# A change to a kernel

A Trainium2 kernel in raw Bass for eight cores. Each change is traced through the code before it is run; then its result is given, and at the end why.

## The inputs

From the reference program:

~~~python
kernel_name = 'mk_seq_postln_d1_jaxref_1024_752de4'
def setup_inputs(seed: int = 0):
    np.random.seed(seed)
    _w = jnp.asarray
    def _L0_attn_setup():
        import jax, jax.numpy as jnp
        import numpy as np
        D_MODEL = 1024
        B, S = (4, 4096)
        def _linear_scan(x_scan, a):
            def combine(l, r):
                al, xl = l
                ar, xr = r
                return (al * ar, ar * xl + xr)
            _, h = jax.lax.associative_scan(combine, (a, x_scan), axis=1)
            return h
        key = jax.random.key(seed)
        ks = jax.random.split(key, 4)
        scale = 1.0 / np.sqrt(D_MODEL)
        return {'x': jax.random.normal(ks[0], (B, S, D_MODEL), dtype=jnp.float32), 'Wg': jax.random.normal(ks[1], (D_MODEL, D_MODEL), dtype=jnp.float32) * scale, 'bg': jnp.zeros((D_MODEL,), dtype=jnp.float32), 'Wv': jax.random.normal(ks[2], (D_MODEL, D_MODEL), dtype=jnp.float32) * scale, 'bv': jnp.zeros((D_MODEL,), dtype=jnp.float32), 'Wd': jax.random.normal(ks[3], (D_MODEL, D_MODEL), dtype=jnp.float32) * scale, 'bd': jnp.ones((D_MODEL,), dtype=jnp.float32)}
    _L0_attn_in = _L0_attn_setup()
    def _L0_ffn_setup():
        import jax, jax.numpy as jnp
        import numpy as np
        DIM = 1024
        def _reference_tuple_inner(x, W_r, W_k, W_v, mu_r, mu_k):
            B, T, C = x.shape
            x_prev = jnp.concatenate([jnp.zeros((B, 1, C), x.dtype), x[:, :-1, :]], axis=1)
            xr = mu_r * x + (1.0 - mu_r) * x_prev
            xk = mu_k * x + (1.0 - mu_k) * x_prev
            r = jax.nn.sigmoid(jnp.einsum('btc,dc->btd', xr, W_r))
            k = jnp.einsum('btc,dc->btd', xk, W_k)
            k_act = jnp.square(jax.nn.relu(k))
            out = r * jnp.einsum('btc,dc->btd', k_act, W_v)
            new_state = x[:, -1, :]
            return (out, new_state)
        key = jax.random.key(seed)
        ks = jax.random.split(key, 6)
        B, T, C = (8, 2048, DIM)
        x = jax.random.normal(ks[0], (B, T, C), dtype=jnp.float32)
        s = 1.0 / np.sqrt(C)
        W_r = jax.random.uniform(ks[1], (C, C), jnp.float32, -s, s)
        W_k = jax.random.uniform(ks[2], (C, C), jnp.float32, -s, s)
        W_v = jax.random.uniform(ks[3], (C, C), jnp.float32, -s, s)
        mu_r = jax.random.uniform(ks[4], (C,), jnp.float32)
        mu_k = jax.random.uniform(ks[5], (C,), jnp.float32)
        return {'x': x, 'W_r': W_r, 'W_k': W_k, 'W_v': W_v, 'mu_r': mu_r, 'mu_k': mu_k}
    _L0_ffn_in = _L0_ffn_setup()
    _d = {
        "L0_attn_x": _L0_attn_in["x"],
        "L0_attn_Wg": _L0_attn_in["Wg"],
        "L0_attn_bg": _L0_attn_in["bg"],
        "L0_attn_Wv": _L0_attn_in["Wv"],
        "L0_attn_bv": _L0_attn_in["bv"],
        "L0_attn_Wd": _L0_attn_in["Wd"],
        "L0_attn_bd": _L0_attn_in["bd"],
        "L0_ffn_W_r": _L0_ffn_in["W_r"],
        "L0_ffn_W_k": _L0_ffn_in["W_k"],
        "L0_ffn_W_v": _L0_ffn_in["W_v"],
        "L0_ffn_mu_r": _L0_ffn_in["mu_r"],
        "L0_ffn_mu_k": _L0_ffn_in["mu_k"],
    }
    _x0 = _d["L0_attn_x"]
    _d["L0_attn_x"] = jax.random.normal(jax.random.fold_in(jax.random.key(seed), 1), (8, 4096, 1024), dtype=_x0.dtype)
    del _x0
    return _d
~~~

## The kernel

This version passes the check below. Parts that the changes do not touch are left out, as marked.

~~~python
import contextlib
import numpy as np
import concourse.bass as bass
import concourse.mybir as mybir
from concourse.bass_utils import run_bass_kernel_spmd
F32 = mybir.dt.float32
BF16 = mybir.dt.bfloat16
AF = mybir.ActivationFunctionType
ALU = mybir.AluOpType
D = 1024
NB = 8
T = 8
N = 512
SEQ = T * N
EPS = 1e-5
LAST = T - 1
H = N // 2
UNITS = [(t, k) for t in range(T) for k in range(NB)]
UIDX = {tk: u for u, tk in enumerate(UNITS)}
NU = len(UNITS)
NSLOT = NU + NB * T
END = NSLOT
STAT_AT = {t: 8 * t + 11 for t in range(T)}
STAT_AT.update({T + t: NU + 8 * t + (11 if t < T - 2 else 10) for t in range(T - 1)})
Q_STATS = {s: q for q, s in STAT_AT.items()}
Q_FIRST = {s + 1: q for q, s in STAT_AT.items()}
Q_SECOND = {s + 2: q for q, s in STAT_AT.items()}
Q_THIRD = {s + 3: q for q, s in STAT_AT.items()}
Q_FOURTH = {s + 4: q for q, s in STAT_AT.items()}
SUM_AT = {}
SQ_AT = {}
# ... lines 32 to 51 left out
MIX_AT = {}
# ... lines 53 to 56 left out
W_AT = {20 + 3 * i: (i // 4, i % 4) for i in range(12)}
ZUSE = {t: (t % 2, t // 2 + 1) for t in range(T)}
def build_nc():
    nc = bass.Bass("TRN2", target_bir_lowering=False)
    xt = nc.dram_tensor("xt", [T, 2, 128, 4 * N], F32, kind="ExternalInput").ap()
    wg_d = nc.dram_tensor("wg", [NB, 128, 1024], F32, kind="ExternalInput").ap()
    wv_d = nc.dram_tensor("wv", [NB, 128, 1024], F32, kind="ExternalInput").ap()
    wd_d = nc.dram_tensor("wd", [NB, 128, 1024], F32, kind="ExternalInput").ap()
    wr_d = nc.dram_tensor("wr", [NB, 128, 1024], F32, kind="ExternalInput").ap()
    wk_d = nc.dram_tensor("wk", [NB, 128, 1024], F32, kind="ExternalInput").ap()
    wo_d = nc.dram_tensor("wvf", [NB, 128, 1024], F32, kind="ExternalInput").ap()
    bpk_d = nc.dram_tensor("bpk", [128, 40], F32, kind="ExternalInput").ap()
    yt = nc.dram_tensor("yt", [T, 128, NB * N], F32, kind="ExternalOutput").ap()
    y1d = nc.dram_tensor("y1d", [128, NB * SEQ], F32, kind="Internal").ap()
    y1d3 = y1d.rearrange("p (k n) -> p k n", k=NB)
    es = contextlib.ExitStack()
    with es:
        def sb(name, shape, dt, stack=es):
            return stack.enter_context(nc.sbuf_tensor(name, shape, dt))
# ... lines 76 to 85 left out
        zs = sb("zs", [128, 4 * N], BF16)
        zq = sb("zq", [128, 4 * N], F32)
        acc = sb("acc", [128, 2 * N], F32)
        zqs = sb("zqs", [128, N], BF16)
        var = sb("var", [128, N], F32)
        bpk = sb("bpk_s", [128, 40], F32)
        ones = sb("ones", [128, 128], BF16)
        carry = sb("carry", [128, NB], F32)
        eps = sb("eps", [128, 1], F32)
        part_a = contextlib.ExitStack()
        wgb = sb("wgb", [128, 8192], BF16, part_a)
        wvb = sb("wvb", [128, 8192], BF16, part_a)
        wdb = sb("wdb", [128, 8192], BF16, part_a)
        xres = sb("xres", [128, 4 * N], F32, part_a)
        sg = sb("sg", [128, 2 * N], F32, part_a)
        aa = sb("aa", [128, 2 * N], F32, part_a)
        part_a.close()
        rb = [sb("r0", [128, NB * N], F32), sb("r1", [128, NB * N], F32)]
        kab = [sb("kab0", [128, NB * N], BF16), sb("kab1", [128, NB * N], BF16)]
# ... lines 105 to 107 left out
        bank = [es.enter_context(nc.psum_tensor(f"b{i}", [128, N], F32)) for i in range(6)]
        psm = es.enter_context(nc.psum_tensor("psm", [128, N], F32))
        psq = es.enter_context(nc.psum_tensor("psq", [128, N], F32))
        def sem(name):
            return es.enter_context(nc.semaphore(name))
# ... lines 113 to 121 left out
        s_yo = [[sem(f"y{i}_out{h}") for h in range(2)] for i in range(2)]
        s_trio, s_grp, s_stat = sem("trio"), sem("grp"), sem("stat")
        s_sg, s_tv, s_sd = sem("sg_done"), sem("tv_done"), sem("sd_done")
        s_msq, s_rs, s_zq = sem("msq"), sem("rs"), sem("zq_done")
        s_rl, s_kab, s_r = sem("rl_done"), sem("kab_done"), sem("r_done")
        s_xs, s_scan, s_var, s_sub, s_app = sem("xs"), sem("scan"), sem("var_done"), sem("sub"), sem("app")
        s_myk, s_myr, s_xk, s_xr, s_om = sem("muy_k"), sem("muy_r"), sem("xk_mix"), sem("xr_mix"), sem("om")
        s_aff, s_car, s_z, s_zs, s_res = sem("aff"), sem("car"), sem("z_add"), sem("zs_done"), sem("res_add")
        s_rend, s_zsv, s_end_st, s_end_sq = sem("res_end"), sem("zs_end"), sem("end_stat"), sem("end_msq")
        s_end_var, s_end_ln, s_end_rs = sem("end_var"), sem("end_ln"), sem("end_rs")
        s_end_sub, s_end_app, s_end_out = sem("end_sub"), sem("end_app"), sem("end_out")
        s_omu, s_zero = sem("omu"), sem("y1_zero")
        s_add1, s_add2, s_add3, s_zqs = sem("sq_add1"), sem("sq_add2"), sem("sq_add3"), sem("zqs_done")
        block = es.enter_context(nc.Block())
        zqb = zq[:, :].bitcast(BF16)
        xf = y1a[:, 0:NB * N]
        y1buf = [y1a, z0]
        xk = [xra, xbf[1]]
        xr = [xbf[0], xrb]
        xin = [xbf[0], xbf[1], xra]
        def blk(t, k):
            return t[:, k * N:(k + 1) * N]
        def ring(t, i, n):
            return t[:, (i % n) * N:(i % n + 1) * N]
        def zcols(q, lo, hi):
            if q >= T:
                return rb[(q - T) % 2][:, lo * N:hi * N]
            return (z0, z1)[ZUSE[q][0]][:, lo * N:hi * N]
        def z3(q, h):
            return zcols(q, 4 * h, 4 * h + 4).rearrange("p (k n) -> p k n", k=4)
        def y1now(t, k):
            return y1buf[t % 2][:, k * (N + 1) + 1:(k + 1) * (N + 1)]
        def half1(k, h):
            first = k * (N + 1) + 1 + h * H
            return y1buf[LAST % 2][:, first:first + H]
        def y1prev(t, k):
            return y1buf[t % 2][:, k * (N + 1):k * (N + 1) + N]
        rend = rb[LAST % 2]
        endv = var
        pm = (psm, bank[(24 * LAST + 32) % 6])
        pq = (psq, bank[(24 * LAST + 33) % 6])
        def cols(h):
            return slice(h * H, (h + 1) * H)
        def half(t, k, h):
            return t[:, k * N + h * H:k * N + (h + 1) * H]
        def halves(t, k, n, h):
            return t[:, k * N:(k + n) * N].rearrange("p (k n) -> p k n", k=n)[:, :, h * H:(h + 1) * H]
        def over4(t):
            return bass.AP(t, 0, [[N, 128], [0, 4], [1, H]])
        mean4 = bass.AP(psm, 0, [[N, 128], [0, 4], [1, N]])
        rstd4 = bass.AP(psq, 0, [[N, 128], [0, 4], [1, N]])
        def wt(w, k, kc):
            return w[:, (k * 8 + kc) * 128:(k * 8 + kc + 1) * 128]
        @block.sync
        def _(sp):
            for k in range(NB):
                sp.dma_start(out=blk(xf, k), in_=xt[0, k // 4][:, (k % 4) * N:(k % 4 + 1) * N]).then_inc(s_xf[k], 16)
            sp.dma_start(out=bpk[:, :], in_=bpk_d).then_inc(s_bpk, 16)
            def load_res(u):
                t, k = UNITS[u]
                sp.wait_ge(s_z, u - 3 if u >= 12 else u - 7)
                sp.dma_start(out=ring(xres, u, 4), in_=xt[t, k // 4][:, (k % 4) * N:(k % 4 + 1) * N]).then_inc(s_xres[u % 4], 16)
            def load_y1(t, k):
                b, n = ZUSE[t]
                sp.wait_ge(s_st[b][k // 4], 16 * n)
                if t == 0:
                    sp.wait_ge(s_zero, 1)
                    sp.dma_start(out=y1now(0, k), in_=y1d3[:, k, 0:N]).then_inc(s_y1[k], 16)
                    return
                b, n = ZUSE[t - 1]
                sp.wait_ge(s_st[b][k // 4], 16 * n)
                if t == 1:
                    sp.wait_ge(s_st[0][0], 16 * ZUSE[6][1])
                    sp.wait_ge(s_st[0][1], 16 * ZUSE[6][1])
                else:
                    sp.wait_ge(s_res, 8 * (t - 2) + k + 1)
                sp.dma_start(out=y1buf[t % 2][:, k * (N + 1):(k + 1) * (N + 1)],
                             in_=y1d3[:, k, t * N - 1:(t + 1) * N]).then_inc(s_y1[k], 16)
            def store(q, h):
                sp.wait_ge(s_app, 2 * q + h + 1)
                if q < T:
                    sp.dma_start(out=y1d3[:, 4 * h:4 * h + 4, q * N:(q + 1) * N],
                                 in_=z3(q, h)).then_inc(s_st[ZUSE[q][0]][h], 16)
                else:
                    sp.dma_start(out=yt[q - T][:, 4 * h * N:(4 * h + 4) * N],
                                 in_=zcols(q, 4 * h, 4 * h + 4)).then_inc(s_yo[(q - T) % 2][h], 16)
            for s in range(END):
                if 8 <= s + 3 < NU:
                    load_res(s + 3)
                if s in Q_THIRD:
                    store(Q_THIRD[s], 0)
                if s in Q_FOURTH:
                    store(Q_FOURTH[s], 1)
                if s == 44:
                    for k in range(NB):
                        load_y1(0, k)
                if s == NU - 1:
                    for k in range(NB):
                        load_y1(1, k)
                if s >= NU + 7:
                    t, j = (s - NU - 7) // 8 + 2, (s - NU - 7) % 8
                    if t < T and j < 3:
                        for k in ((0, 1), (2, 3, 4), (5, 6, 7))[j]:
                            load_y1(t, k)
            yl = yt[LAST].rearrange("p (k n) -> p k n", k=NB)
            for h in range(2):
                for j in range(2):
                    sp.wait_ge(s_end_app, 2 * h + j + 1)
                    sp.dma_start(out=yl[:, 4 * j:4 * j + 4, cols(h)],
                                 in_=halves(rend, 4 * j, 4, h)).then_inc(s_end_out, 16)
            for i in range(2):
                for h in range(2):
                    sp.wait_ge(s_yo[i][h], 16 * (T // 2 - i))
            sp.wait_ge(s_end_out, 64)
        @block.gpsimd
        def _(g):
            def load_x(t, h):
                if t >= 3:
                    last = UIDX[(t - 3, NB - 1)]
                    g.wait_ge(s_trio, 3 * last + 3)
                g.dma_start(out=xin[t % 3][:, 4 * h * N:(4 * h + 4) * N], in_=xt[t, h]).then_inc(s_xbf[t % 3], 16)
            def load_wa(k):
                cols = slice(k * 1024, (k + 1) * 1024)
                g.dma_start(out=wgb[:, cols], in_=wg_d[k]).then_inc(s_wa[k][0], 16)
                g.dma_start(out=wvb[:, cols], in_=wv_d[k]).then_inc(s_wa[k][1], 16)
                g.dma_start(out=wdb[:, cols], in_=wd_d[k]).then_inc(s_wa[k][2], 16)
            load_wa(0)
            g.wait_ge(s_xf[4], 16)
            for k in range(1, 4):
                load_wa(k)
            def affine(u):
                g.wait_ge(s_sd, u + 1)
                g.tensor_scalar(out=ring(aa, u, 2), in0=ring(aa, u, 2), scalar1=0.998, scalar2=0.001,
                                op0=ALU.mult, op1=ALU.add).then_inc(s_aff, 1)
            def z_add(u):
                t, k = UNITS[u]
                g.wait_ge(s_scan, u + 1)
                zb = zcols(t, k, k + 1)
                g.tensor_copy(out=carry[:, k:k + 1], in_=zb[:, N - 1:N]).then_inc(s_car, 1)
                g.wait_ge(s_car, u + 1)
                if t == 0:
                    residual = blk(xf, k)
                else:
                    g.wait_ge(s_xres[u % 4], 16 * (u // 4 - 1))
                    residual = ring(xres, u, 4)
                g.tensor_tensor(out=zb, in0=zb, in1=residual, op=ALU.add).then_inc(s_z, 1)
            def pair_sum(q, k):
                if q < T:
                    g.wait_ge(s_z, UIDX[(q, 4 + k)] + 1)
                else:
                    g.wait_ge(s_res, 8 * (q - T) + 4 + k + 1)
                if q >= 1:
                    g.wait_ge(s_stat, q)
                g.tensor_tensor(out=blk(zs, k), in0=zcols(q, k, k + 1), in1=zcols(q, 4 + k, 5 + k),
                                op=ALU.add).then_inc(s_zs, 1)
            def res_add(t, k):
                g.wait_ge(s_om, 8 * t + k + 1)
                zb = blk(rb[t % 2], k)
                g.tensor_tensor(out=zb, in0=zb, in1=y1now(t, k), op=ALU.add).then_inc(s_res, 1)
            for s in range(END):
                if s < NU:
# ... lines 283 to 298 left out
                if s == 12:
                    g.wait_ge(s_z, 8)
                    g.memset(bass.AP(y1a, 0, [[NB * (N + 1), 128], [N + 1, NB]]), 0.0).then_inc(s_zero, 1)
                if s in W_AT:
                    of, c = W_AT[s]
                    cols_c = slice(c * 2048, (c + 1) * 2048)
                    if of == 0:
                        g.dma_start(out=wrb[:, cols_c].rearrange("p (k n) -> p k n", k=2), in_=wr_d[2 * c:2 * c + 2].rearrange("k p n -> p k n")).then_inc(s_wr, 16)
                    elif of == 1:
                        g.dma_start(out=wob[:, cols_c].rearrange("p (k n) -> p k n", k=2), in_=wo_d[2 * c:2 * c + 2].rearrange("k p n -> p k n")).then_inc(s_wo, 16)
                    else:
                        g.dma_start(out=wkb[:, cols_c].rearrange("p (k n) -> p k n", k=2), in_=wk_d[2 * c:2 * c + 2].rearrange("k p n -> p k n")).then_inc(s_wk, 16)
            def res_half(j):
                h, k = j // 8, j % 8
                g.wait_ge(s_om, 8 * LAST + j + 1)
                zb = half(rend, k, h)
                g.tensor_tensor(out=zb, in0=zb, in1=half1(k, h), op=ALU.add).then_inc(s_res, 1)
            def pair_half(h, k):
                g.wait_ge(s_res, 8 * LAST + 8 * h + 4 + k + 1)
                g.tensor_tensor(out=half(zs, k, h), in0=half(rend, k, h), in1=half(rend, 4 + k, h),
                                op=ALU.add).then_inc(s_zs, 1)
            for h in range(2):
                for k in range(NB - h):
                    res_half(8 * h + k)
                    if h == 1 and 4 <= k < 6:
                        pair_half(h, k - 4)
        @block.scalar
        def _(a):
            a.wait_ge(s_bpk, 16)
            a.wait_ge(s_const, 4)
            def evac(u):
                t, k = UNITS[u]
                b = 3 * (u % 2)
                if u >= 2:
                    a.wait_ge(s_scan, u - 1)
                a.wait_ge(s_trio, 3 * u + 1)
# ... lines 335 to 342 left out
            def square(q, p):
                if q < T:
                    a.wait_ge(s_z, UIDX[(q, 2 * p + 1)] + 1)
                else:
                    a.wait_ge(s_res, 8 * (q - T) + 2 * p + 2)
                if p >= 2:
                    a.wait_ge(s_add1, q + 1)
                elif q >= 1:
                    a.wait_ge(s_zqs, q)
                a.activation(out=zq[:, (p % 2) * 2 * N:(p % 2 + 1) * 2 * N], in_=zcols(q, 2 * p, 2 * p + 2),
                             func=AF.Square).then_inc(s_zq, 1)
            def square_mean(q):
                a.wait_ge(s_stat, q + 1)
                a.activation(out=var[:, :], in_=psm[:, :], func=AF.Square).then_inc(s_msq, 1)
            def rstd(q):
                a.wait_ge(s_var, q + 1)
                a.activation(out=var[:, :], in_=var[:, :], func=AF.Ln, bias=eps[:, 0:1]).then_inc(s_msq, 1)
                a.wait_ge(s_msq, 2 * q + 2)
                a.activation(out=psq[:, :], in_=var[:, :], func=AF.Exp, scale=-0.5).then_inc(s_rs, 1)
            def relu(n):
                t, k = n // 8, n % 8
                gidx = 24 * t + k
                a.wait_ge(s_grp, gidx + 1)
                if n >= 2:
                    a.wait_ge(s_kab, n - 1)
                else:
                    a.wait_ge(s_scan, NU)
                a.activation(out=ring(rl, n, 2), in_=bank[gidx % 6][:, :], func=AF.Relu).then_inc(s_rl, 1)
            def relu_square(n):
                t, k = n // 8, n % 8
                a.wait_ge(s_rl, n + 1)
                if t >= 2:
                    a.wait_ge(s_grp, 24 * (t - 2) + 24)
                a.activation(out=blk(kab[t % 2], k), in_=ring(rl, n, 2), func=AF.Square).then_inc(s_kab, 1)
            def gate(n):
                t, k = n // 8, n % 8
                gidx = 24 * t + 8 + k
                a.wait_ge(s_grp, gidx + 1)
                if t >= 2:
                    a.wait_ge(s_yo[t % 2][k // 4], 16 * (t // 2))
                a.activation(out=blk(rb[t % 2], k), in_=bank[gidx % 6][:, :], func=AF.Sigmoid).then_inc(s_r, 1)
            def muy_k(t, k):
                a.wait_ge(s_y1[k], 16 * (t + 1))
                if t == 1 and k < 2:
                    a.wait_ge(s_xr, 8)
                elif 8 * t + k >= 2:
                    a.wait_ge(s_xk, 8 * t + k - 1)
                a.activation(out=ring(muy, k, 2), in_=y1now(t, k), func=AF.Copy,
                             scale=bpk[:, 32 + k:33 + k]).then_inc(s_myk, 1)
            def muy_r(t, k):
                a.wait_ge(s_y1[k], 16 * (t + 1))
                if t == 0 and k < 2:
                    a.wait_ge(s_xk, 8)
                elif t == 1 and k < 2:
                    a.wait_ge(s_scan, NU)
                else:
                    a.wait_ge(s_xr, 8 * t + k - 1)
                a.activation(out=ring(muy2 if t else muy, k, 2), in_=y1now(t, k), func=AF.Copy,
                             scale=bpk[:, 24 + k:25 + k]).then_inc(s_myr, 1)
            for s in range(END):
                if s in Q_FIRST:
# ... lines 404 to 419 left out
                if NU - 15 <= s < NU - 7:
                    muy_k(0, s - NU + 15)
                if NU - 7 <= s < NU + 1:
                    muy_r(0, s - NU + 7)
                for t, k in MIX_AT.get(s, ()):
                    muy_k(t, k)
                    muy_r(t, k)
                if s in Q_FIRST:
                    rstd(Q_FIRST[s])
            def square_half(h, k, n, added, count):
                a.wait_ge(added, count)
                if h == 0 and k == 0:
                    a.wait_ge(s_stat, 2 * T - 1)
                a.activation(out=halves(zqb, k, n, h), in_=halves(rend, k, n, h), func=AF.Square).then_inc(s_zq, 1)
            def statistics(h):
                a.wait_ge(s_end_st, h + 1)
                a.activation(out=endv[:, cols(h)], in_=pm[h][:, 0:H], func=AF.Square).then_inc(s_end_sq, 1)
                a.wait_ge(s_end_var, h + 1)
                a.activation(out=endv[:, cols(h)], in_=endv[:, cols(h)], func=AF.Ln,
                             bias=eps[:, 0:1]).then_inc(s_end_ln, 1)
                a.wait_ge(s_end_ln, h + 1)
                a.activation(out=pq[h][:, 0:H], in_=endv[:, cols(h)], func=AF.Exp,
                             scale=-0.5).then_inc(s_end_rs, 1)
            for k in range(0, NB, 2):
                square_half(0, k, 2, s_res, 8 * LAST + k + 2)
            statistics(0)
            for k in range(0, 6, 2):
                square_half(1, k, 2, s_res, 8 * LAST + 8 + k + 2)
            square_half(1, 6, 1, s_res, 8 * LAST + 8 + 7)
            square_half(1, 7, 1, s_rend, 1)
            statistics(1)
        @block.vector
        def _(v):
            v.memset(ones[:, :], 1.0 / D).then_inc(s_const, 1)
            v.memset(zs[:, 0:N], 0.0).then_inc(s_const, 1)
            v.memset(carry[:, :], 0.0).then_inc(s_const, 1)
            v.memset(eps[:, :], EPS).then_inc(s_const, 1)
            for k in range(NB):
                v.wait_ge(s_xf[k], 16)
                v.tensor_copy(out=blk(xbf[0], k), in_=blk(xf, k)).then_inc(s_xc, 1)
            v.wait_ge(s_bpk, 16)
            v.wait_ge(s_const, 4)
            v.tensor_scalar(out=omu[:, :], in0=bpk[:, 24:40], scalar1=-1.0, scalar2=1.0,
                            op0=ALU.mult, op1=ALU.add).then_inc(s_omu, 1)
            v.wait_ge(s_omu, 1)
            def product(u):
                b = 3 * (u % 2)
                v.wait_ge(s_sg, u + 1)
                v.wait_ge(s_tv, u + 1)
                v.tensor_tensor(out=ring(sg, u, 2), in0=ring(sg, u, 2), in1=bank[b + 1][:, :],
                                op=ALU.mult).then_inc(s_xs, 1)
            def scan(u):
                t, k = UNITS[u]
                v.wait_ge(s_aff, u + 1)
                v.wait_ge(s_xs, u + 1)
                if t >= 1:
                    v.wait_ge(s_car, UIDX[(t - 1, k)] + 1)
                b, n = ZUSE[t]
                if n >= 2:
                    v.wait_ge(s_st[b][k // 4], 16 * (n - 1))
                v.tensor_tensor_scan(out=zcols(t, k, k + 1), data0=ring(aa, u, 2), data1=ring(sg, u, 2),
                                     initial=carry[:, k:k + 1], op0=ALU.mult, op1=ALU.add).then_inc(s_scan, 1)
            def variance(q):
                v.wait_ge(s_msq, 2 * q + 1)
                v.tensor_tensor(out=var[:, :], in0=psq[:, :], in1=var[:, :],
                                op=ALU.subtract).then_inc(s_var, 1)
            def centre(q, h):
                v.wait_ge(s_zs, 4 * q + 4)
                v.wait_ge(s_zq, 4 * q + 4)
                v.tensor_tensor(out=z3(q, h), in0=z3(q, h), in1=mean4, op=ALU.subtract).then_inc(s_sub, 1)
            def scale(q, h):
                v.wait_ge(s_rs, q + 1)
                v.wait_ge(s_sub, 2 * q + h + 1)
                v.tensor_tensor(out=z3(q, h), in0=z3(q, h), in1=rstd4, op=ALU.mult).then_inc(s_app, 1)
            def add_first(q):
                v.wait_ge(s_zq, 4 * q + 2)
                v.tensor_tensor(out=acc[:, :], in0=zq[:, 0:2 * N], in1=zq[:, 2 * N:4 * N],
                                op=ALU.add).then_inc(s_add1, 1)
            def add_second(q):
                v.wait_ge(s_zq, 4 * q + 4)
                v.tensor_tensor(out=zq[:, 0:2 * N], in0=zq[:, 0:2 * N], in1=zq[:, 2 * N:4 * N],
                                op=ALU.add).then_inc(s_add2, 1)
            def add_third(q):
                v.wait_ge(s_add2, q + 1)
                v.tensor_tensor(out=acc[:, :], in0=acc[:, :], in1=zq[:, 0:2 * N], op=ALU.add).then_inc(s_add3, 1)
                v.wait_ge(s_add3, q + 1)
                if q >= 1:
                    v.wait_ge(s_stat, q)
                v.tensor_tensor(out=zqs[:, :], in0=acc[:, 0:N], in1=acc[:, N:2 * N],
                                op=ALU.add).then_inc(s_zqs, 1)
            def mix_k(t, k):
                v.wait_ge(s_myk, 8 * t + k + 1)
                if t == 0:
                    v.wait_ge(s_zero, 1)
                if t < 2:
                    v.wait_ge(s_trio, 3 * UIDX[((5, 7)[t], NB - 1)] + 3)
                else:
                    v.wait_ge(s_grp, 24 * (t - 2) + 8)
                v.scalar_tensor_tensor(out=blk(xk[t % 2], k), in0=y1prev(t, k), scalar=omu[:, 8 + k:9 + k],
                                       in1=ring(muy, k, 2), op0=ALU.mult, op1=ALU.add).then_inc(s_xk, 1)
            def mix_r(t, k):
                v.wait_ge(s_myr, 8 * t + k + 1)
                if t == 0:
                    v.wait_ge(s_trio, 3 * UIDX[(6, NB - 1)] + 3)
                elif t == 1:
                    v.wait_ge(s_z, NU)
                else:
                    v.wait_ge(s_grp, 24 * (t - 2) + 16)
                v.scalar_tensor_tensor(out=blk(xr[t % 2], k), in0=y1prev(t, k), scalar=omu[:, k:k + 1],
                                       in1=ring(muy2 if t else muy, k, 2), op0=ALU.mult,
                                       op1=ALU.add).then_inc(s_xr, 1)
            def gated(t, k):
                gidx = 24 * t + 16 + k
                v.wait_ge(s_r, 8 * t + k + 1)
                v.wait_ge(s_grp, gidx + 1)
                zb = blk(rb[t % 2], k)
                v.tensor_tensor(out=zb, in0=zb, in1=bank[gidx % 6][:, :], op=ALU.mult).then_inc(s_om, 1)
            for s in range(END):
                if s in ADD1_AT and s < NU + 8:
# ... lines 539 to 569 left out
                if NU - 7 <= s < NU + 1:
                    mix_r(0, s - NU + 7)
                for t, k in MIX_AT.get(s, ()):
                    mix_k(t, k)
                    mix_r(t, k)
            def gated_half(j):
                h, k = j // 8, j % 8
                v.wait_ge(s_r, 8 * LAST + k + 1)
                v.wait_ge(s_grp, 24 * LAST + 16 + j + 1)
                zb = half(rend, k, h)
                v.tensor_tensor(out=zb, in0=zb, in1=bank[(24 * LAST + 16 + j) % 6][:, 0:H],
                                op=ALU.mult).then_inc(s_om, 1)
            def variance_half(h):
                v.wait_ge(s_end_sq, h + 1)
                v.tensor_tensor(out=endv[:, cols(h)], in0=pq[h][:, 0:H], in1=endv[:, cols(h)],
                                op=ALU.subtract).then_inc(s_end_var, 1)
            def centre_half(h, j):
                zb = halves(rend, 4 * j, 4, h)
                v.tensor_tensor(out=zb, in0=zb, in1=over4(pm[h]), op=ALU.subtract).then_inc(s_end_sub, 1)
            def scale_half(h, j):
                v.wait_ge(s_end_rs, h + 1)
                v.wait_ge(s_end_sub, 2 * h + j + 1)
                zb = halves(rend, 4 * j, 4, h)
                v.tensor_tensor(out=zb, in0=zb, in1=over4(pq[h]), op=ALU.mult).then_inc(s_end_app, 1)
            def pair_first(k):
                v.wait_ge(s_res, 8 * LAST + 4 + k + 1)
                if k == 0:
                    v.wait_ge(s_stat, 2 * T - 1)
                v.tensor_tensor(out=half(zs, k, 0), in0=half(rend, k, 0), in1=half(rend, 4 + k, 0),
                                op=ALU.add).then_inc(s_zsv, 1)
            for j in range(6):
                gated_half(j)
            for j in range(6, 10):
                gated_half(j)
                pair_first(j - 6)
            gated_half(10)
            variance_half(0)
            gated_half(11)
            centre_half(0, 0)
            gated_half(12)
            centre_half(0, 1)
            gated_half(13)
            scale_half(0, 0)
            gated_half(14)
            gated_half(15)
            v.wait_ge(s_om, 8 * LAST + 16)
            v.tensor_tensor(out=half(rend, 7, 1), in0=half(rend, 7, 1), in1=half1(7, 1),
                            op=ALU.add).then_inc(s_rend, 1)
            v.wait_ge(s_res, 8 * LAST + 15)
            v.tensor_tensor(out=half(zs, 2, 1), in0=half(rend, 2, 1), in1=half(rend, 6, 1),
                            op=ALU.add).then_inc(s_zsv, 1)
            v.wait_ge(s_rend, 1)
            v.tensor_tensor(out=half(zs, 3, 1), in0=half(rend, 3, 1), in1=half(rend, 7, 1),
                            op=ALU.add).then_inc(s_zsv, 1)
            scale_half(0, 1)
            variance_half(1)
            centre_half(1, 0)
            centre_half(1, 1)
            scale_half(1, 0)
            scale_half(1, 1)
        @block.tensor
        def _(p):
            p.wait_ge(s_const, 4)
            for _ in range(36):
                p.matmul(out=psm[:, :], lhsT=ones[:, :], rhs=zs[:, 0:N], start=True, stop=True)
            def trio(u):
                t, k = UNITS[u]
                b = 3 * (u % 2)
                if u == 0:
# ... lines 639 to 659 left out
            def group(t, i):
# ... lines 661 to 663 left out
                if old < 0:
                    u = NU - 2 + gidx // 3
                    p.wait_ge((s_sg, s_xs, s_sd)[gidx % 3], u + 1)
                else:
                    p.wait_ge((s_rl, s_r, s_om)[old % 24 // 8], 8 * (old // 24) + old % 8 + 1)
                w = (wkb, wrb, wob)[kind]
                rhs = (xk[t % 2], xr[t % 2], kab[t % 2])[kind]
# ... lines 671 to 682 left out
            def stats(q):
                if q >= 1:
                    p.wait_ge(s_app, 2 * q)
                for k in range(4):
                    p.wait_ge(s_zs, 4 * q + k + 1)
                    p.matmul(out=psm[:, :], lhsT=ones[:, :], rhs=blk(zs, k), start=(k == 0), stop=(k == 3))
                p.wait_ge(s_zqs, q + 1)
                p.matmul(out=psq[:, :], lhsT=ones[:, :], rhs=zqs[:, :], start=True, stop=True).then_inc(s_stat, 1)
            for s in range(END):
# ... lines 692 to 700 left out
            def out_half(j):
                h, k = j // 8, j % 8
                gidx = 24 * LAST + 16 + j
                if j < 6:
                    p.wait_ge(s_r, 8 * LAST + j + 3)
                else:
                    p.wait_ge(s_om, 8 * LAST + j - 5)
                for kc in range(NB):
                    if j == 0:
                        p.wait_ge(s_kab, 8 * LAST + kc + 1)
                    mm = p.matmul(out=bank[gidx % 6][:, 0:H], lhsT=wt(wob, k, kc), rhs=half(kab[LAST % 2], kc, h),
                                  start=(kc == 0), stop=(kc == NB - 1))
                mm.then_inc(s_grp, 1)
            def stat_half(h):
                if h == 0:
                    p.wait_ge(s_app, 2 * (2 * T - 1))
                else:
                    p.wait_ge(s_om, 8 * LAST + 12)
                sums = 4 * (2 * T - 1)
                for k in range(NB - 2 * h):
                    p.wait_ge(s_zq, sums + 4 * h + k // 2 + 1)
                    p.matmul(out=pq[h][:, 0:H], lhsT=ones[:, :], rhs=half(zqb, k, h), start=(k == 0),
                             stop=(k == NB - 1))
                for k in range(4):
                    if h == 0:
                        p.wait_ge(s_zsv, k + 1)
                    elif k < 2:
                        p.wait_ge(s_zs, sums + k + 1)
                    else:
                        p.wait_ge(s_zsv, 4 + k - 1)
                    mm = p.matmul(out=pm[h][:, 0:H], lhsT=ones[:, :], rhs=half(zs, k, h), start=(k == 0),
                                  stop=(k == 3))
                for k in range(NB - 2 * h, NB):
                    p.wait_ge(s_zq, sums + 4 + k - 2)
                    mm = p.matmul(out=pq[h][:, 0:H], lhsT=ones[:, :], rhs=half(zqb, k, h), start=False,
                                  stop=(k == NB - 1))
                mm.then_inc(s_end_st, 1)
            for j in range(11):
                out_half(j)
# ... lines 740 to 744 left out
def slab_lin(w):
    return np.ascontiguousarray(
        np.asarray(w, np.float32).reshape(8, 128, 8, 128)
        .transpose(2, 1, 0, 3).reshape(NB, 128, 1024))
def kernel(L0_attn_x, L0_attn_Wg, L0_attn_bg, L0_attn_Wv, L0_attn_bv, L0_attn_Wd,
           L0_attn_bd, L0_ffn_W_r, L0_ffn_W_k, L0_ffn_W_v, L0_ffn_mu_r, L0_ffn_mu_k):
    x = np.asarray(L0_attn_x, dtype=np.float32)
    B = x.shape[0]
# ... lines 753 to 765 left out
    in_maps = []
    for b in range(B):
        m = dict(shared)
        m["xt"] = np.ascontiguousarray(
            x[b].reshape(T, N, 2, 4, 128).transpose(0, 2, 4, 3, 1)).reshape(T, 2, 128, 4 * N)
        in_maps.append(m)
    res = run_bass_kernel_spmd(nc, in_maps, core_ids=list(range(B)))
    out = np.empty((B, SEQ, D), dtype=np.float32)
    for b in range(B):
        out[b] = np.asarray(res.results[b]["yt"]).reshape(T, 128, NB, N).transpose(0, 3, 2, 1).reshape(SEQ, D)
    return out
~~~

## The check

Each version is built for the chip and then run in the instruction-level simulator with its race detector on. The run must end, and the outputs must be finite and agree with the reference within bounds. A version can fail by a data race, a semaphore race, a deadlock, NaN or inf, wrong values, a read of memory that it has not written, or a refusal by the build. The simulator fills memory that was never written with NaN and refuses most reads of bytes that still belong to an earlier tile. The race detector takes semaphore waits and drains, with what follows from them, as order. Queue order serves between TensorE's matmuls and transposes, except in the row-tile case below; on another engine it does not order a compute instruction's write after an earlier compute instruction's read, whatever the distance. It also counts as data races, when nothing orders them, two engines on one PSUM bank and 32-partition quadrant, reads included; two matmuls from different row tiles of one tiling mode into one bank and quadrant; and two Pool instructions in which different Q7 cores both read or both write the same 16 partitions, the cores being counted from each operand's start partition. A wait on an engine's compute instruction covers its earlier compute instructions. Most reads of SBUF or PSUM bytes last written under another tensor's name are refused, padding included.

## Change 1, to the kernel above

~~~diff
--- before.py
+++ after.py
@@ -92,6 +92,7 @@
         ones = sb("ones", [128, 128], BF16)
         carry = sb("carry", [128, NB], F32)
         eps = sb("eps", [128, 1], F32)
+        warm = sb("warm", [128, 1], F32)
         part_a = contextlib.ExitStack()
         wgb = sb("wgb", [128, 8192], BF16, part_a)
         wvb = sb("wvb", [128, 8192], BF16, part_a)
@@ -130,6 +131,8 @@
         s_rend, s_zsv, s_end_st, s_end_sq = sem("res_end"), sem("zs_end"), sem("end_stat"), sem("end_msq")
         s_end_var, s_end_ln, s_end_rs = sem("end_var"), sem("end_ln"), sem("end_rs")
         s_end_sub, s_end_app, s_end_out = sem("end_sub"), sem("end_app"), sem("end_out")
+        s_end_mc, s_end_rc = sem("end_mean_copy"), sem("end_rs_copy")
+        s_end_subg, s_end_appg, s_end_outg = sem("end_sub_g"), sem("end_app_g"), sem("end_out_g")
         s_omu, s_zero = sem("omu"), sem("y1_zero")
         s_add1, s_add2, s_add3, s_zqs = sem("sq_add1"), sem("sq_add2"), sem("sq_add3"), sem("zqs_done")
         block = es.enter_context(nc.Block())
@@ -166,8 +169,14 @@
             return t[:, k * N + h * H:k * N + (h + 1) * H]
         def halves(t, k, n, h):
             return t[:, k * N:(k + n) * N].rearrange("p (k n) -> p k n", k=n)[:, :, h * H:(h + 1) * H]
-        def over4(t):
-            return bass.AP(t, 0, [[N, 128], [0, 4], [1, H]])
+        def rhalf(k, n, h):
+            return rend[:, h * 4 * N + k * H:h * 4 * N + (k + n) * H]
+        def rblocks(k, n, h):
+            return rhalf(k, n, h).rearrange("p (k n) -> p k n", k=n)
+        def over(t, n):
+            return bass.AP(t, 0, [[N, 128], [0, n], [1, H]])
+        def over_acc(first, n):
+            return bass.AP(acc, first, [[2 * N, 128], [0, n], [1, H]])
         mean4 = bass.AP(psm, 0, [[N, 128], [0, 4], [1, N]])
         rstd4 = bass.AP(psq, 0, [[N, 128], [0, 4], [1, N]])
         def wt(w, k, kc):
@@ -223,16 +232,21 @@
                     if t < T and j < 3:
                         for k in ((0, 1), (2, 3, 4), (5, 6, 7))[j]:
                             load_y1(t, k)
-            yl = yt[LAST].rearrange("p (k n) -> p k n", k=NB)
-            for h in range(2):
-                for j in range(2):
-                    sp.wait_ge(s_end_app, 2 * h + j + 1)
-                    sp.dma_start(out=yl[:, 4 * j:4 * j + 4, cols(h)],
-                                 in_=halves(rend, 4 * j, 4, h)).then_inc(s_end_out, 16)
+            def store_end(h, lo, hi, count):
+                first = h * 4 * N + lo * H
+                sp.wait_ge(s_end_app, count)
+                sp.dma_start(out=yt[LAST][:, first:first + (hi - lo) * H],
+                             in_=rhalf(lo, hi - lo, h)).then_inc(s_end_out, 16)
+            store_end(0, 0, 2, 1)
+            store_end(0, 2, 4, 2)
+            store_end(0, 4, 6, 3)
+            store_end(1, 0, 2, 4)
+            store_end(1, 2, 5, 5)
             for i in range(2):
                 for h in range(2):
                     sp.wait_ge(s_yo[i][h], 16 * (T // 2 - i))
-            sp.wait_ge(s_end_out, 64)
+            sp.wait_ge(s_end_out, 5 * 16)
+            sp.wait_ge(s_end_outg, 2 * 16)
         @block.gpsimd
         def _(g):
             def load_x(t, h):
@@ -311,17 +325,28 @@
             def res_half(j):
                 h, k = j // 8, j % 8
                 g.wait_ge(s_om, 8 * LAST + j + 1)
-                zb = half(rend, k, h)
-                g.tensor_tensor(out=zb, in0=zb, in1=half1(k, h), op=ALU.add).then_inc(s_res, 1)
+                g.tensor_tensor(out=rhalf(k, 1, h), in0=rhalf(k, 1, h), in1=half1(k, h),
+                                op=ALU.add).then_inc(s_res, 1)
             def pair_half(h, k):
                 g.wait_ge(s_res, 8 * LAST + 8 * h + 4 + k + 1)
-                g.tensor_tensor(out=half(zs, k, h), in0=half(rend, k, h), in1=half(rend, 4 + k, h),
+                g.tensor_tensor(out=half(zs, k, h), in0=rhalf(k, 1, h), in1=rhalf(4 + k, 1, h),
                                 op=ALU.add).then_inc(s_zs, 1)
+            def apply_pool(h, lo, n):
+                g.wait_ge(s_end_st, h + 1)
+                g.wait_ge(s_end_mc, h + 1)
+                g.tensor_tensor(out=rblocks(lo, n, h), in0=rblocks(lo, n, h), in1=over_acc(h * H, n),
+                                op=ALU.subtract).then_inc(s_end_subg, 1)
+                g.wait_ge(s_end_rc, h + 1)
+                g.wait_ge(s_end_subg, h + 1)
+                g.tensor_tensor(out=rblocks(lo, n, h), in0=rblocks(lo, n, h), in1=over_acc(N + h * H, n),
+                                op=ALU.mult).then_inc(s_end_appg, 1)
             for h in range(2):
                 for k in range(NB - h):
                     res_half(8 * h + k)
-                    if h == 1 and 4 <= k < 6:
+                    if h == 1 and 4 <= k:
                         pair_half(h, k - 4)
+            apply_pool(0, 6, 2)
+            apply_pool(1, 5, 3)
         @block.scalar
         def _(a):
             a.wait_ge(s_bpk, 16)
@@ -378,6 +403,13 @@
                 t, k = n // 8, n % 8
                 gidx = 24 * t + 8 + k
                 a.wait_ge(s_grp, gidx + 1)
+                if t == LAST:
+                    a.wait_ge(s_yo[t % 2][0], 16 * (t // 2))
+                    a.wait_ge(s_yo[t % 2][1], 16 * (t // 2))
+                    a.activation(out=rend[:, :].rearrange("p (h k n) -> p h k n", h=2, k=NB)[:, :, k, :],
+                                 in_=bank[gidx % 6][:, :].rearrange("p (h n) -> p h n", h=2),
+                                 func=AF.Sigmoid).then_inc(s_r, 1)
+                    return
                 if t >= 2:
                     a.wait_ge(s_yo[t % 2][k // 4], 16 * (t // 2))
                 a.activation(out=blk(rb[t % 2], k), in_=bank[gidx % 6][:, :], func=AF.Sigmoid).then_inc(s_r, 1)
@@ -426,20 +458,25 @@
                     muy_r(t, k)
                 if s in Q_FIRST:
                     rstd(Q_FIRST[s])
+            a.activation(out=warm[:, :], in_=eps[:, :], func=AF.Ln)
             def square_half(h, k, n, added, count):
                 a.wait_ge(added, count)
                 if h == 0 and k == 0:
                     a.wait_ge(s_stat, 2 * T - 1)
-                a.activation(out=halves(zqb, k, n, h), in_=halves(rend, k, n, h), func=AF.Square).then_inc(s_zq, 1)
+                a.activation(out=halves(zqb, k, n, h), in_=rblocks(k, n, h), func=AF.Square).then_inc(s_zq, 1)
             def statistics(h):
                 a.wait_ge(s_end_st, h + 1)
-                a.activation(out=endv[:, cols(h)], in_=pm[h][:, 0:H], func=AF.Square).then_inc(s_end_sq, 1)
+                if h == 0:
+                    a.wait_ge(s_zqs, 2 * T - 1)
+                a.activation(out=acc[:, h * H:(h + 1) * H], in_=pm[h][:, 0:H], func=AF.Copy).then_inc(s_end_mc, 1)
                 a.wait_ge(s_end_var, h + 1)
                 a.activation(out=endv[:, cols(h)], in_=endv[:, cols(h)], func=AF.Ln,
                              bias=eps[:, 0:1]).then_inc(s_end_ln, 1)
                 a.wait_ge(s_end_ln, h + 1)
                 a.activation(out=pq[h][:, 0:H], in_=endv[:, cols(h)], func=AF.Exp,
                              scale=-0.5).then_inc(s_end_rs, 1)
+                a.activation(out=acc[:, N + h * H:N + (h + 1) * H], in_=endv[:, cols(h)], func=AF.Exp,
+                             scale=-0.5).then_inc(s_end_rc, 1)
             for k in range(0, NB, 2):
                 square_half(0, k, 2, s_res, 8 * LAST + k + 2)
             statistics(0)
@@ -448,6 +485,10 @@
             square_half(1, 6, 1, s_res, 8 * LAST + 8 + 7)
             square_half(1, 7, 1, s_rend, 1)
             statistics(1)
+            for h, lo in ((0, 6), (1, 5)):
+                a.wait_ge(s_end_appg, h + 1)
+                a.dma_start(out=yt[LAST][:, h * 4 * N + lo * H:(h + 1) * 4 * N],
+                            in_=rhalf(lo, NB - lo, h)).then_inc(s_end_outg, 16)
         @block.vector
         def _(v):
             v.memset(ones[:, :], 1.0 / D).then_inc(s_const, 1)
@@ -576,26 +617,33 @@
                 h, k = j // 8, j % 8
                 v.wait_ge(s_r, 8 * LAST + k + 1)
                 v.wait_ge(s_grp, 24 * LAST + 16 + j + 1)
-                zb = half(rend, k, h)
-                v.tensor_tensor(out=zb, in0=zb, in1=bank[(24 * LAST + 16 + j) % 6][:, 0:H],
+                v.tensor_tensor(out=rhalf(k, 1, h), in0=rhalf(k, 1, h), in1=bank[(24 * LAST + 16 + j) % 6][:, 0:H],
                                 op=ALU.mult).then_inc(s_om, 1)
             def variance_half(h):
-                v.wait_ge(s_end_sq, h + 1)
+                v.wait_ge(s_end_st, h + 1)
+                if h == 0:
+                    v.wait_ge(s_rs, 2 * T - 1)
+                v.tensor_copy(out=endv[:, cols(h)], in_=pm[h][:, 0:H]).then_inc(s_end_sq, 1)
+                v.wait_ge(s_end_sq, 2 * h + 1)
+                v.tensor_tensor(out=endv[:, cols(h)], in0=endv[:, cols(h)], in1=endv[:, cols(h)],
+                                op=ALU.mult).then_inc(s_end_sq, 1)
+                v.wait_ge(s_end_sq, 2 * h + 2)
                 v.tensor_tensor(out=endv[:, cols(h)], in0=pq[h][:, 0:H], in1=endv[:, cols(h)],
                                 op=ALU.subtract).then_inc(s_end_var, 1)
-            def centre_half(h, j):
-                zb = halves(rend, 4 * j, 4, h)
-                v.tensor_tensor(out=zb, in0=zb, in1=over4(pm[h]), op=ALU.subtract).then_inc(s_end_sub, 1)
-            def scale_half(h, j):
+            def centre_half(h, lo, n):
+                v.wait_ge(s_end_st, h + 1)
+                v.tensor_tensor(out=rblocks(lo, n, h), in0=rblocks(lo, n, h), in1=over(pm[h], n),
+                                op=ALU.subtract).then_inc(s_end_sub, 1)
+            def scale_half(h, lo, n, count):
                 v.wait_ge(s_end_rs, h + 1)
-                v.wait_ge(s_end_sub, 2 * h + j + 1)
-                zb = halves(rend, 4 * j, 4, h)
-                v.tensor_tensor(out=zb, in0=zb, in1=over4(pq[h]), op=ALU.mult).then_inc(s_end_app, 1)
+                v.wait_ge(s_end_sub, count)
+                v.tensor_tensor(out=rblocks(lo, n, h), in0=rblocks(lo, n, h), in1=over(pq[h], n),
+                                op=ALU.mult).then_inc(s_end_app, 1)
             def pair_first(k):
                 v.wait_ge(s_res, 8 * LAST + 4 + k + 1)
                 if k == 0:
                     v.wait_ge(s_stat, 2 * T - 1)
-                v.tensor_tensor(out=half(zs, k, 0), in0=half(rend, k, 0), in1=half(rend, 4 + k, 0),
+                v.tensor_tensor(out=half(zs, k, 0), in0=rhalf(k, 1, 0), in1=rhalf(4 + k, 1, 0),
                                 op=ALU.add).then_inc(s_zsv, 1)
             for j in range(6):
                 gated_half(j)
@@ -605,28 +653,27 @@
             gated_half(10)
             variance_half(0)
             gated_half(11)
-            centre_half(0, 0)
+            centre_half(0, 0, 2)
             gated_half(12)
-            centre_half(0, 1)
+            centre_half(0, 2, 2)
             gated_half(13)
-            scale_half(0, 0)
+            scale_half(0, 0, 2, 1)
             gated_half(14)
             gated_half(15)
             v.wait_ge(s_om, 8 * LAST + 16)
-            v.tensor_tensor(out=half(rend, 7, 1), in0=half(rend, 7, 1), in1=half1(7, 1),
+            v.tensor_tensor(out=rhalf(7, 1, 1), in0=rhalf(7, 1, 1), in1=half1(7, 1),
                             op=ALU.add).then_inc(s_rend, 1)
-            v.wait_ge(s_res, 8 * LAST + 15)
-            v.tensor_tensor(out=half(zs, 2, 1), in0=half(rend, 2, 1), in1=half(rend, 6, 1),
+            v.wait_ge(s_rend, 1)
+            v.tensor_tensor(out=half(zs, 3, 1), in0=rhalf(3, 1, 1), in1=rhalf(7, 1, 1),
                             op=ALU.add).then_inc(s_zsv, 1)
-            v.wait_ge(s_rend, 1)
-            v.tensor_tensor(out=half(zs, 3, 1), in0=half(rend, 3, 1), in1=half(rend, 7, 1),
-                            op=ALU.add).then_inc(s_zsv, 1)
-            scale_half(0, 1)
+            scale_half(0, 2, 2, 2)
             variance_half(1)
-            centre_half(1, 0)
-            centre_half(1, 1)
-            scale_half(1, 0)
-            scale_half(1, 1)
+            centre_half(1, 0, 2)
+            centre_half(0, 4, 2)
+            centre_half(1, 2, 3)
+            scale_half(0, 4, 2, 4)
+            scale_half(1, 0, 2, 3)
+            scale_half(1, 2, 3, 5)
         @block.tensor
         def _(p):
             p.wait_ge(s_const, 4)
@@ -724,10 +771,10 @@
                 for k in range(4):
                     if h == 0:
                         p.wait_ge(s_zsv, k + 1)
-                    elif k < 2:
+                    elif k < 3:
                         p.wait_ge(s_zs, sums + k + 1)
                     else:
-                        p.wait_ge(s_zsv, 4 + k - 1)
+                        p.wait_ge(s_zsv, 5)
                     mm = p.matmul(out=pm[h][:, 0:H], lhsT=ones[:, :], rhs=half(zs, k, h), start=(k == 0),
                                   stop=(k == 3))
                 for k in range(NB - 2 * h, NB):
@@ -772,5 +819,7 @@
     res = run_bass_kernel_spmd(nc, in_maps, core_ids=list(range(B)))
     out = np.empty((B, SEQ, D), dtype=np.float32)
     for b in range(B):
-        out[b] = np.asarray(res.results[b]["yt"]).reshape(T, 128, NB, N).transpose(0, 3, 2, 1).reshape(SEQ, D)
+        y = np.asarray(res.results[b]["yt"])
+        out[b, :LAST * N] = y[:LAST].reshape(LAST, 128, NB, N).transpose(0, 3, 2, 1).reshape(LAST * N, D)
+        out[b, LAST * N:] = y[LAST].reshape(128, 2, NB, H).transpose(1, 3, 2, 0).reshape(N, D)
     return out
~~~

### Trace

1. The hunks in order.
 - `warm` is a new [128,1] F32 SBUF tensor, and five semaphores are added (`s_end_mc`, `s_end_rc`, `s_end_subg`, `s_end_appg`, `s_end_outg`).
 - `over4` becomes `over`; `rhalf`, `rblocks` and `over_acc` are new, and `rend` is laid out half first.
 - sync: five `store_end` stores replace four.
 - gpsimd: `res_half` and `pair_half` use `rhalf`, `pair_half` runs for k=4..6, and two `apply_pool` calls are added.
 - scalar: `gate` has a LAST branch, a `warm` Ln is added, `statistics` copies the mean and a second rstd to `acc`, and two DMAs are added.
 - vector: `variance_half` squares the mean itself, the centre/scale pieces are smaller, and one pair add moves away.
 - tensor: the waits in `stat_half` change. Host: the last tile is decoded in a new order.

2. Layout of `rend`. H=256 and N=512, so `rhalf(k,1,h)` starts at 2048h+256k. For (0,0) it covers 0:256, for (3,1) 2816:3072, and for (7,1) 3840:4096, the end of the tensor. The gate writes `"p (h k n) -> p h k n", h=2, k=NB` at index k, which is columns 256k and 2048+256k, the same two places. Both operands of that activation have shape [128,2,256]. `rblocks(5,3,1)` gives [128,3,256], the same shape as `over_acc(H,3)`, which reads `acc` 256:512 with row step 1024 = 2N.

3. Does the gate overwrite data that is still being stored? Block k now spans parts of both old store halves. The branch waits `s_yo[1][0]` and `s_yo[1][1]` for 16*(7//2)=48. Tiles t=1, 3 and 5 each add 16 to both, so all three earlier stores from `rb[1]` have landed. Closed by those two waits.

4. `warm`: the Ln reads `eps`, which VectorE memsets, and ScalarE begins with `a.wait_ge(s_const, 4)`. Ln(1e-5) is finite, and nothing reads `warm`. `warm` itself holds 4 bytes per partition; the total cannot be formed from the printed allocations.

5. The Pool pair adds. k=4, 5, 6 at h=1 give `pair_half(1,0..2)`. The last waits `s_res` >= 56+8+7=71, and `res_half(14)` makes it 71. `s_zs` goes from 60 to 63, and `stat_half(1)` waits 61, 62 and 63. The fourth block waits `s_zsv` 5: four from `pair_first`, one from the remaining vector add. Could `half(zs,2,1)` be overwritten while stats(14) still reads it? Pool has waited `s_om` for `gated_half(14)`, which VectorE issues after the `s_stat` wait of 15 in `pair_first(0)`, so that read is over.

6. Centre and scale counts. `s_end_sub` rises in the order (0,0), (0,2), (1,0), (0,4), (1,2), giving 1..5. The scales wait 1, 2, 4, 3 and 5 for exactly those pieces. `s_end_app` rises as (0,0), (0,2), (0,4), (1,0), (1,2), and `store_end` waits 1..5 in the same order. The columns stored are blocks 0-5 at h=0 and 0-4 at h=1. Pool takes 6-7 and 5-7, and ScalarE stores these after `s_end_appg` 1 and 2. All sixteen half blocks are covered once. The final waits are 80 and 32, which match five and two DMAs.

7. Do in-place centres overwrite blocks that squares or pair sums still read? `s_end_st` h+1 comes from the final matmul of `stat_half(h)`, which waited on the squares (`s_zq`) and on all pair sums (`s_zs`/`s_zsv`). Each centre and each `apply_pool` waits it. That closes the `rend` side.

8. `acc`: its last old reader is `add_third(14)`, which makes `s_zqs` 15. ScalarE waits `s_zqs` >= 2T-1=15 before the first copy. Pool reads it after `s_end_mc` and `s_end_rc`. `var`: the vector copy into `endv` waits `s_rs` 15, the completion of the last Exp reading it. `s_end_sq` is 1, 2 for h=0 and 3, 4 for h=1, as the waits 2h+1 and 2h+2 ask.

9. The PSUM banks of the statistics. Before, ScalarE squared `pm[h]` and VectorE held off until `s_end_sq`. Now ScalarE runs
 `a.wait_ge(s_end_st, h + 1)`, for h=0 `a.wait_ge(s_zqs, 2 * T - 1)`, then `a.activation(out=acc[:, h * H:(h + 1) * H], in_=pm[h][:, 0:H], func=AF.Copy)`.
 VectorE runs
 `v.wait_ge(s_end_st, h + 1)`, for h=0 `v.wait_ge(s_rs, 2 * T - 1)`, then `v.tensor_copy(out=endv[:, cols(h)], in_=pm[h][:, 0:H])`.
 Does anything order these two reads of one bank? For h=0, `pm[0]` is `psm` and both become ready when `s_end_st` reaches 1. `s_zqs` 15 and `s_rs` 15 both belong to the statistics of q=14, long past by then, and neither is raised by one of the two copies.

10. Could a later edge supply the order? ScalarE's copy raises `s_end_mc`, which only Pool waits, in `apply_pool`. VectorE's copy raises `s_end_sq`, which only VectorE waits. ScalarE's wait on `s_end_var` follows its own copy, so it leaves the copy free. VectorE's first wait on later ScalarE work is `s_end_rs` in `scale_half`, after the copy and after `centre_half(0, 0, 2)`, which also reads `psm` with only `s_end_st` in front. Both instructions span all 128 partitions. The Trainium skill's PSUM page says two engines on one bank and quadrant collide, ScalarE reads against VectorE reads included, and the check counts reads too.

11. The second half repeats it. `pm[1]` is bank 200 % 6 = 2. ScalarE's copy waits `s_end_st` 2, VectorE's copy waits the same, and no edge joins them. By contrast `pq[h]` is in order: ScalarE's Exp writes it after `s_end_var`, and `scale_half` reads it after `s_end_rs`.

12. Remaining places. Bank reuse by `stat_half(1)` (banks 2 and 3) is covered by `s_om` 56+12, past `gated_half(10)` and `gated_half(11)`. The kept waits show no cycle: from other engines Pool's applies need only `s_end_st`, `s_end_mc` and `s_end_rc`, and ScalarE waits `s_end_appg` only after both `statistics` calls. On the host, `reshape(128, 2, NB, H).transpose(1, 3, 2, 0)` yields (h, n, k, p), the right token and channel order. `out_half` and the issue of `stat_half` are partly left out, but no unseen tensor line can order the two copies, since both follow the same `s_end_st`.

13. Weighing: arithmetic, counts and layout hold, so neither wrong values nor a hang is expected. The removed `s_end_sq` handshake leaves the ScalarE and VectorE reads of `psm`, and later of bank 2, without any order on every schedule. The forecast is a data race on a PSUM bank, met first at h=0 between the ScalarE mean copy and the VectorE copy in `variance_half(0)`.

Verdict before the run: it fails with a data race (chance of passing: 4 in 100).

### Result

The version failed with a data race.

~~~text
PsumBankConflict: PSUM bank conflict (core 0): DVE READ(psm) and the earlier Activation READ(psm) both use PSUM bank 6, partitions 0-31, and nothing orders them: the earlier instruction is Activation instruction #623 and engine DVE is only synchronized with Activation instructions through #622.
Prior Instruction I-3004 : ACT Activation out=[dt.float32@acc_set:[[1024, 128], [1, 256]]] in=[dt.float32@psm_set:[[512, 128], [1, 256]], 0, 1, 0] func=ActivationFunctionType.Copy  update:S[end_mean_copy]++1
Current Instruction I-4493 : DVE TensorCopy out=[dt.float32@var_set:[[512, 128], [1, 256]]] in=[dt.float32@psm_set:[[512, 128], [1, 256]]]  update:S[end_msq]++1
~~~

## Trying a fix

Steps 9 and 10 found it: #623, copying `psm` to `acc`, against the `tensor_copy` of `pm[0]`; bank 2 repeats it. A wait on `s_end_mc` must precede VectorE's reads. The dropped `s_res` 71 wait also left `rhalf(3, 1, 1)` unordered after Pool's `res_half(11)`; count 68 suffices.

~~~diff
--- before.py
+++ after.py
@@ -624,4 +624,5 @@
                 if h == 0:
                     v.wait_ge(s_rs, 2 * T - 1)
+                v.wait_ge(s_end_mc, h + 1)
                 v.tensor_copy(out=endv[:, cols(h)], in_=pm[h][:, 0:H]).then_inc(s_end_sq, 1)
                 v.wait_ge(s_end_sq, 2 * h + 1)
@@ -665,4 +666,5 @@
                             op=ALU.add).then_inc(s_rend, 1)
             v.wait_ge(s_rend, 1)
+            v.wait_ge(s_res, 8 * LAST + 12)
             v.tensor_tensor(out=half(zs, 3, 1), in0=rhalf(3, 1, 1), in1=rhalf(7, 1, 1),
                             op=ALU.add).then_inc(s_zsv, 1)
~~~

Each `variance_half` now follows ScalarE's mean copy, and every centre follows it in VectorE's queue, so both banks are covered. ScalarE's copy precedes its `s_end_var` wait, and for h=1 needs only the earlier `s_rend`, so no cycle forms. Pool reaches `s_res` 68 from `gated_half(11)`, issued earlier. No space or count changes. The remaining risk is another fault hidden behind the first, perhaps in the left-out tensor lines; a pass is likely. Chance of passing: 88 in 100.

The patched version passed the check.

The run confirms that the patched version passes the check; it was not run on a chip. The first wait cures the bank race and gives up only the overlap of the two mean copies. The `s_res` wait was not tested alone. "Must precede" is too strong: an order the other way would also serve. For h=1, "needs only the earlier `s_rend`" is false: ScalarE also waits `s_end_st` 2 and `s_res` up to 71.

## Why change 1 failed

The rule comes from the message and the check's text: two engines may not use one PSUM bank and quadrant unordered, reads included. Before the change, `v.wait_ge(s_end_sq, h + 1)` kept VectorE's reads behind ScalarE's Square. The second rule is that a read needs an edge from another engine's write; `s_res` 71 supplied it for block 3.

A chip can be harmed. The Trainium skill's PSUM page measures overlapping ScalarE and VectorE reads of one bank and quadrant as `PSUM_COLLISION`, status 1004, mostly with wrong read data. Both copies here are released by the same `s_end_st` value, so overlap is likely (not run).

The trace in hindsight. The forecast was right, and steps 9 and 10 decided it. The failing result does not reach bank 2 in step 11; that pair was not reported by itself.

Step 7's "That closes the `rend` side" is false. The block 3 pair add reads `rhalf(3,1,1)`, written by Pool's `res_half(11)`, which brings `s_res` to 56+12=68. The change dropped `v.wait_ge(s_res, 8 * LAST + 15)` (71), and the highest `s_res` wait left on VectorE was 64, in `pair_first(3)`; `s_rend` is VectorE's own. The trace missed this second race. No run reported it, because the first one stopped at the bank conflict. Step 13's "neither wrong values nor a hang is expected" passes over it too: if `res_half(11)` came late, the pair sum would be formed without its addition and the mean of the second half would be wrong. Step 12 rests partly on left-out lines, and says so.

To carry over. When a change gives a second engine its own read of a PSUM bank in place of a handshake, look for a semaphore edge between the two readers. When a block is moved to another engine, check which later reads relied on the wait that left with it.
